# A change to a kernel

A Trainium2 kernel in raw Bass. Each change is traced through the code before it is run; then its result is given, and at the end why.

## The inputs

The reference program's inputs, by name, type and shape:

~~~text
x: float32 [8, 256, 128]
ctx_1024: float32 [8, 256, 128]
mask_BxSxS2_bf1: bool [8, 256, 256]
L0_attn_mem: float32 [64, 128]
L0_attn_wq: float32 [128, 128]
L0_attn_wk: float32 [128, 128]
L0_attn_wv: float32 [128, 128]
L0_attn_wo: float32 [128, 128]
L0_attn_w1: float32 [512, 128]
L0_attn_b1: float32 [512]
L0_attn_w2: float32 [128, 512]
L0_attn_b2: float32 [128]
L0_attn_lin1: float32 [128, 128]
L0_attn_lin2: float32 [128, 128]
L0_attn_alpha: float32 []
L0_attn_theta: float32 []
L0_xattn_wq: float32 [128, 128]
L0_xattn_bq: float32 [128]
L0_xattn_wk: float32 [128, 128]
L0_xattn_bk: float32 [128]
L0_xattn_wv: float32 [128, 128]
L0_xattn_bv: float32 [128]
L0_xattn_wo: float32 [128, 128]
L0_xattn_bo: float32 [128]
L0_ffn_router_w: float32 [8, 128]
L0_ffn_w1: float32 [8, 128, 512]
L0_ffn_w2: float32 [8, 512, 128]
L1_attn_W_Q: float32 [128, 128]
L1_attn_W_K: float32 [128, 128]
L1_attn_W_V: float32 [128, 128]
L1_xattn_igate_w: float32 [8, 384]
L1_xattn_igate_b: float32 [8]
L1_xattn_fgate_w: float32 [8, 384]
L1_xattn_fgate_b: float32 [8]
L1_xattn_out_w: float32 [128]
L1_ffn_gate_w: float32 [8, 128]
L1_ffn_gate_b: float32 [8]
L1_ffn_expert_w: float32 [8, 128, 128]
L1_ffn_expert_b: float32 [8, 128]
~~~

## The kernel

This version passes the check below. Parts that the changes do not touch are left out, as marked.

~~~python
from contextlib import ExitStack
import concourse.bass as bass
from concourse import mybir
F32 = mybir.dt.float32
BF16 = mybir.dt.bfloat16
U8 = mybir.dt.uint8
U32 = mybir.dt.uint32
ALU = mybir.AluOpType
ACT = mybir.ActivationFunctionType
AX = mybir.AxisListType
P = 128
B, S, D = 8, 256, 128
NB = 2
STEPS = B // NB
T = NB * S
NC = T // P
QC = S // P
M = 64
KW = M + S
HID = 512
FC = HID // P
H0, DH0 = 4, 32
WIN = 64
KB = P + WIN
H1, DH1 = 16, 8
# ... lines 26 to 29 left out
NEG = -float(2 ** 100)
TERMS = [(0, 0), (0, 1), (0, 2), (1, 0), (1, 1), (2, 0)]
class Signal:
    def __init__(self, sem, per=1, primed=0):
        self.sem, self.per, self.primed = sem, per, primed
    def at(self, step, n=None):
        return self.sem, step * self.per + (self.per if n is None else n) + self.primed
    def before(self, step):
        return self.sem, step * self.per + self.primed
    def prime(self, eng):
        eng.sem_inc(self.sem, self.primed)
# ... lines 41 to 43 left out
class Chain:
    def __init__(self, eng, links, step):
        self.eng, self.links, self.step, self.n = eng, links, step, 0
    def link(self, ins, apart=None):
        self.n += 1
        ins.then_inc(self.links.sem, 1)
        if apart:
            wait_apart(self.eng, apart, *self.links.at(self.step, self.n))
        else:
            self.eng.wait_ge(*self.links.at(self.step, self.n))
    def close(self):
        assert self.n == self.links.per, (self.links.sem, self.n)
def decoder_kernel(nc, a, out, parts_dram):
    with ExitStack() as ctx:
        def sb(name, shape, dt=F32, scope=ctx):
            return scope.enter_context(nc.sbuf_tensor(name, shape, dt))
        def signal(name, per=1, primed=0):
            return Signal(ctx.enter_context(nc.semaphore(name)), per, primed)
        bank = [ctx.enter_context(nc.psum_tensor(f"bank{i}", [P, 512], F32)) for i in range(8)]
        square = ["L0_attn_wqT", "L0_attn_wkT", "L0_attn_wvT", "L0_attn_woT", "L0_attn_lin1T", "L0_attn_lin2T",
# ... lines 64 to 66 left out
        w1T = sb("w1T", [P, HID])
        w2 = sb("w2", [P, HID])
        w2T = sb("w2T", [P, FC, P])
        w1T_new = sb("w1T_new", [P, HID])
        w2T_new = sb("w2T_new", [P, FC, P])
        b1 = sb("b1", [P, FC])
        b1_new = sb("b1_new", [P, FC])
        b2 = sb("b2", [P, 1])
        b2_new = sb("b2_new", [P, 1])
        b1_rows = sb("b1_rows", [P, HID])
# ... lines 77 to 79 left out
        moe_w2 = sb("moe_w2", [P, E, FC, P])
# ... lines 81 to 84 left out
        gates_w = sb("gates_w", [P, 3, 40])
# ... lines 86 to 91 left out
        ident = sb("ident", [P, P])
        ident_b = sb("ident_b", [P, P], BF16)
        ones = sb("ones", [P, P])
        ones_b = sb("ones_b", [P, P], BF16)
        before_b = sb("before_b", [P, P], BF16)
        future_b = sb("future_b", [P, P], BF16)
        past_b = sb("past_b", [P, P], BF16)
        window = sb("window", [P, KB])
        mem_mask = sb("mem_mask", [M, M])
        head_sel = sb("head_sel", [96, H1, P], BF16)
        row_sel = sb("row_sel", [96, P], BF16)
        iota_e = sb("iota_e", [P, E])
        minus_half = sb("minus_half", [P, 32])
        vT_all = sb("vT_all", [P, STEPS * T])
        hT = sb("hT", [P, FC, T + M])
# ... lines 107 to 122 stand in the diff
        exp_a = signal("exp_a", NU)
        norm_a = signal("norm_a", NU)
        pT_a = signal("pT_a", NU)
        pTa_copied = signal("pTa_copied", NU)
        pTb_copied = signal("pTb_copied", NU)
        pv_a = signal("pv_a", NU)
        oT_copied = signal("oT_copied", 2)
        swa_ready = signal("swa_ready", 2)
        vT_copied = signal("vT_copied", 2)
        zT_a = signal("zT_a", FC + 1)
        hT_a = signal("hT_a", 2 * FC)
        pred_a = signal("pred_a", 1)
# ... lines 135 to 152 stand in the diff
        q_stack = sb("q_stack", [P, H1 // 2, T], BF16)
        k_stack = sb("k_stack", [P, H1 // 2, 2, T], BF16)
        v_aug = sb("v_aug", [P, NC, H1, 32])
        neg_max = sb("neg_max", [96, S], BF16)
        seen = sb("seen", [P, E])
# ... lines 158 to 164 left out
        x_in_used = signal("x_in_used", primed=1)
        ctx_used = signal("ctx_used", primed=1)
        zT_b = signal("zT_b", FC)
        hT_b = signal("hT_b", FC)
# ... lines 169 to 193 left out
        XU = NB * H1
# ... lines 195 to 260 left out
        xin = sb("xin", [P, NB, KW], scope=scope_a)
        xtok = sb("xtok", [P, NC + 1, P], scope=scope_a)
        qT_mem = sb("qT_mem", [P, M], scope=scope_a)
        kpad = sb("kpad", [P, H0, NB, KW], scope=scope_a)
        stats = sb("stats", [P, 2, 16], scope=scope_a)
        oT = sb("oT", [P, T + M], scope=scope_a)
        vT_mem = sb("vT_mem", [P, M], scope=scope_a)
        eT = sb("eT", [P, T + M], scope=scope_a)
        etok = sb("etok", [P, NC + 1, P], scope=scope_a)
        grad1 = sb("grad1", [P, HID], scope=scope_a)
        grad2 = sb("grad2", [P, HID], scope=scope_a)
        dz_sum = sb("dz_sum", [P, HID], scope=scope_a)
        e_sum = sb("e_sum", [P, P], scope=scope_a)
        stage = ExitStack()
        qT = sb("qT", [P, T], scope=stage)
        vtok = sb("vtok", [P, NB, 3, P], scope=stage)
# ... lines 277 to 281 left out
        zt = sb("zt", [P, 2, HID], scope=stage)
        sg = sb("sg", [P, 2, HID], scope=stage)
        ht = sb("ht", [P, 2, HID], scope=stage)
        sl = sb("sl", [P, 2, HID], scope=stage)
        dz = sb("dz", [P, 2, HID], scope=stage)
# ... lines 287 to 331 left out
        mx = sb("mx", [P, QC, H1], scope=stage)
# ... lines 333 to 336 left out
        stage.close()
        stage = ExitStack()
        he = sb("he", [P, 2, FC, T], scope=stage)
        stage.close()
# ... lines 341 to 347 left out
        stage.close()
# ... lines 349 to 367 left out
        stage.close()
        stage = ExitStack()
        fb_row = sb("fb_row", [1, 1, E * P], scope=stage)
        fb_m = sb("fb_m", [1, E * P], BF16, scope=stage)
        stage.close()
        scope_b.close()
        block = ctx.enter_context(nc.Block())
# ... lines 375 to 380 stand in the diff
            (w1T[:], a["L0_attn_w1T"]), (w2[:], a["L0_attn_w2"]),
            (w2T[:], a["L0_attn_w2T"].rearrange("(k p) d -> p k d", p=P)),
            (b1[:], a["L0_attn_b1_cols"]),
            (b2[:], a["L0_attn_b2"].unsqueeze(1)),
            (b1_rows[:], a["L0_attn_b1"].partition_broadcast(P)),
            (rate[:, 0:1], a["L0_attn_alpha"].partition_broadcast(P)),
            (rate[:, 1:2], a["L0_attn_theta"].partition_broadcast(P)),
            (xtok[0:M, NC, :], a["L0_attn_mem"]),
            (xin[:, 0, 0:M], a["L0_attn_memT"]),
            (xin[:, 1, 0:M], a["L0_attn_memT"]),
        ]
        late_w = [
# ... lines 393 to 405 left out
            (gates_w[:, :, 0:8], a["L1_xattn_igate_wT"].rearrange("(j p) e -> p j e", p=P)),
            (gates_w[:, :, 32:40], a["L1_xattn_fgate_wT"].rearrange("(j p) e -> p j e", p=P)),
        ]
        late_loaded = signal("late_loaded")
        @block.sync
        def _(sp):
            out_saved.prime(sp)
# ... lines 413 to 421 stand in the diff
                sp.wait_ge(*x_in_used.before(i))
                sp.dma_start(xT_in[:], a["xT"][:, rows]).then_inc(b_x_loaded.sem, 16)
                sp.dma_start(x_in[:], a["x"].rearrange("b s d -> (b s) d")[rows, :].rearrange("(c p) d -> p c d", p=P)).then_inc(b_x_loaded.sem, 16)
                sp.wait_ge(*ctx_used.before(i))
                sp.dma_start(ctxT[:], a["ctxT"][:, rows]).then_inc(b_ctx_loaded.sem, 16)
                sp.dma_start(ctx_tok[:], a["ctx_1024"].rearrange("b s d -> (b s) d")[rows, :].rearrange("(c p) d -> p c d", p=P)).then_inc(b_ctx_loaded.sem, 16)
                sp.dma_start(mask_q[:], a["mask_BxSxS2_bf1"].rearrange("b q k -> (b q) k")[rows, :].rearrange("(c p) k -> p c k", p=P)).then_inc(b_ctx_loaded.sem, 16)
                sp.dma_start(mask_k[:], a["maskT"].rearrange("b k q -> (b k) q")[rows, :].rearrange("(c p) q -> p c q", p=P)).then_inc(b_ctx_loaded.sem, 16)
                for h in range(H2):
                    r = slice(DH2 * h, DH2 * h + DH2)
                    sp.dma_start(kpad2[r, h, :], a["ctxT"][r, rows]).then_inc(b_ctx_loaded.sem, 16)
                for n, (ready, parts, stacked) in enumerate([(k_parts_ready, k_parts, k_stacked), (q_parts_ready, q_parts, q_stacked)]):
                    sp.wait_ge(*ready.at(i))
                    sp.dma_start(parts_dram[n].rearrange("j d t -> d j t"), parts[:]).then_inc(parts_saved.sem, 16)
                    sp.wait_ge(*parts_saved.at(i, 16 * (n + 1)))
                    for s in range(2):
                        for r, term in enumerate(TERMS):
                            src = parts_dram[n, term[1 - n]].rearrange("(p s d) t -> s d p t", s=2, d=DH1)[s]
                            dst = slice(64 * s + DH1 * r, 64 * s + DH1 * (r + 1))
                            sp.dma_start(k_stack[dst, :, s, :] if n == 0 else q_stack[dst, :, :], src).then_inc(stacked.sem, 16)
                sp.wait_ge(*x_norm.at(i))
                sp.dma_start(out.rearrange("b s d -> (b s) d")[rows, :].rearrange("(c p) d -> p c d", p=P), Y[:]).then_inc(out_saved.sem, 16)
            sp.wait_ge(*out_saved.before(STEPS))
# ... lines 445 to 460 stand in the diff
            pool.iota(iota_e[:], pattern=[[1, E]], base=0, channel_multiplier=0, allow_small_or_imprecise_dtypes=True)
# ... lines 462 to 497 stand in the diff
                    else:
                        pool.wait_ge(*bias_summed.at(i, c))
                    if c == 0:
# ... lines 501 to 507 stand in the diff
                    pool.tensor_tensor(rstd[:], var_eps[:], minus_half[:, 0:NC], ALU.pow).then_inc(rstd_ready.sem, 1)
                wait_apart(pool, passed, *b_ctx_loaded.at(i))
                pool.tensor_scalar(add_q[:], mask_q[:], -1.0, -NEG, ALU.add, ALU.mult)
                pool.tensor_scalar(add_k[:], mask_k[:], -1.0, -NEG, ALU.add, ALU.mult).then_inc(masks_ready.sem, 1)
                rsqrt(1)
                pool.wait_ge(*kh_ready.at(i))
                pool_chain = Chain(pool, pool_b, i)
                pool_chain.link(pool.tensor_tensor(kr[:], kf[:], k_parts[:, 0, :], ALU.subtract), passed)
                pool_chain.link(pool.tensor_copy(k_parts[:, 1, :], kr[:]))
                pool.tensor_tensor(k_parts[:, 2, :], kr[:], k_parts[:, 1, :], ALU.subtract).then_inc(k_parts_ready.sem, 1)
# ... lines 518 to 524 left out
                pool.tensor_scalar(v2_aug[:, :, :, 0:DH2], ctx_tok[:].rearrange("p c (h d) -> p c h d", h=H2), float(DH2) ** -0.5, None, ALU.mult).then_inc(v2_ready.sem, 1)
                pool.wait_ge(*var2_ready.at(i))
                pool.tensor_tensor(hrs[:], hm[:, 2, :], minus_half[:, 0:NC * H2], ALU.pow).then_inc(rstd2_ready.sem, 1)
                rsqrt(5)
                rsqrt(6)
# ... lines 530 to 536 stand in the diff
            pe.matmul(bank[1][:, M:2 * M], w["L0_attn_wkT"][:], xin[:, 0, 0:M], start=True, stop=True).then_inc(mem_qk.sem, 1)
# ... lines 538 to 555 stand in the diff
                        pe.wait_ge(*max_a.at(i, u - 1))
                    for h in range(H0):
                        dst = s_banks(u)[h // 2]
                        col = (h % 2) * KB
                        if c is None:
                            last = pe.matmul(dst[0:M, col:col + M], qT_mem[:], kpad[:, h, 0, 0:M], start=True, stop=True)
                        else:
                            last = pe.matmul(dst[:, col:col + KB], qT[:, b * S + c * P:b * S + (c + 1) * P],
                                             kpad[:, h, b, c * P:c * P + KB], start=True, stop=True)
                    last.then_inc(scores_a.sem, 1)
                def transposes(u):
                    b, c = units[u]
                    if u == 0:
                        pe.wait_ge(*v_copied.at(i))
# ... lines 570 to 574 left out
                    for h in range(H0):
                        if c is None:
                            last = pe.transpose(bank[3][0:M, h * P:h * P + M], probs[0:M, s, h, 0:M], ident[0:M, 0:M])
                        else:
                            pe.transpose(bank[3][:, h * P:(h + 1) * P], probs[:, s, h, 0:P], ident[:])
                            last = pe.transpose(bank[4][0:WIN, h * P:(h + 1) * P], probs[:, s, h, P:KB], ident[:])
                    last.then_inc(pT_a.sem, 1)
                def outputs(u):
                    b, c = units[u]
# ... lines 584 to 586 left out
                    for h in range(H0):
                        r = slice(DH0 * h, DH0 * h + DH0)
                        if c is None:
                            last = pe.matmul(bank[1][r, 0:M], vtok[0:M, 0, 0, r], probsT_a[0:M, s, h * P:h * P + M], start=True, stop=True)
                        else:
                            dst = bank[7][r, (b * QC + c) * P:(b * QC + c + 1) * P]
                            pe.matmul(dst, vtok[:, b, c, r], probsT_a[:, s, h * P:(h + 1) * P], start=True, stop=False)
# ... lines 594 to 613 stand in the diff
                pe.wait_ge(*hT_a.at(i))
                for k in range(FC):
                    pe.matmul(bank[3][:], w2T[:, k, :], hT[:, k, 0:T], start=(k == 0), stop=(k == FC - 1))
                for k in range(FC):
                    last = pe.matmul(bank[4][:, 0:M], w2T[:, k, :], hT[:, k, T:T + M], start=(k == 0), stop=(k == FC - 1))
                last.then_inc(pred_a.sem, 1)
                pe.wait_ge(*e_ready.at(i))
                for c in range(NC):
                    pe.transpose(bank[7][:, c * P:(c + 1) * P], eT[:, c * P:(c + 1) * P], ident[:])
                pe.transpose(bank[1][0:M, 0:P], eT[:, T:T + M], ident[:]).then_inc(eT_tr.sem, 1)
                pe.wait_ge(*vT_copied.at(i))
                pe.wait_ge(*etok_copied.at(i))
                def z_and_dh(c):
                    n = P if c < NC else M
                    zb, db = zd_banks(c)
                    if c >= 2:
                        pe.wait_ge(*dz_ready.at(i, c - 1))
                    x_c = xin[:, c // QC, M + (c % QC) * P:M + (c % QC + 1) * P] if c < NC else xin[:, 0, 0:M]
                    pe.matmul(zb[0:n], x_c, w1T[:], start=True, stop=True)
# ... lines 633 to 638 stand in the diff
                    pe.matmul(bank[0][:], xtok[0:n, c, :], dz[0:n, s], start=(c == 0), stop=(c == NC))
                    pe.matmul(bank[3][:], etok[0:n, c, :], ht[0:n, s], start=(c == 0), stop=(c == NC)).then_inc(grads_ready.sem, 1)
                    if c + 2 <= NC:
                        z_and_dh(c + 2)
            pe.wait_ge(*grads_added.before(STEPS))
            pe.wait_ge(*bias_summed.before(STEPS))
            for k in range(FC):
                pe.matmul(bank[1][:, k:k + 1], dz_sum[:, k * P:(k + 1) * P], ones[:, 0:1], start=True, stop=True)
            pe.matmul(bank[1][:, FC:FC + 1], e_sum[:], ones[:, 0:1], start=True, stop=True)
            for k in range(FC):
                last = pe.transpose(bank[4][:, k * P:(k + 1) * P], grad2[:, k * P:(k + 1) * P], ident[:])
# ... lines 650 to 652 left out
            pe.wait_ge(late_loaded.sem, 16 * len(late_w))
            with pe.Fori(0, STEPS) as i:
                def x_transpose(n):
                    pe.wait_ge(*x_norm.at(i, n))
                    for c in range(NC):
                        last = pe.transpose(bank[7][:, c * P:(c + 1) * P], X[:, c, :], ident[:])
# ... lines 659 to 661 left out
                pe.wait_ge(*f_added.before(i))
                for k in range(FC):
                    pe.matmul(bank[4 + k][:], w1T_new[:, k * P:(k + 1) * P], xT_in[:], start=True, stop=True).then_inc(zT_b.sem, 1)
                for k in range(FC):
                    pe.wait_ge(*hT_b.at(i, k + 1))
                    last = pe.matmul(bank[2][:], w2T_new[:, k, :], hT[:, k, 0:T], start=(k == 0), stop=(k == FC - 1))
                last.then_inc(out_mem.sem, 1)
                pe.matmul(bank[3][:], w["L0_attn_lin1T"][:], vT_all[:, bass.ds(i * T, T)], start=True, stop=True).then_inc(lin1.sem, 1)
# ... lines 670 to 672 left out
                for c in range(NC):
                    last = pe.transpose(bank[5][:, c * P:(c + 1) * P], g1[:, c * P:(c + 1) * P], ident[:])
# ... lines 675 to 686 left out
                for b in range(NB):
                    for h in range(H1):
                        n = b * H1 + h
                        if h >= 4:
                            pe.wait_ge(*s_read.at(i, n - 3))
                        elif b > 0:
                            pe.wait_ge(*exp_ready.at(i, n - H1 + 13))
# ... lines 694 to 698 left out
                    pe.wait_ge(*s_read.at(i, (b + 1) * H1))
# ... lines 700 to 705 left out
                    def scores_T(h):
# ... lines 707 to 709 left out
                        for c in range(QC):
                            dst = bank[4 + h % 4][:, c * S:(c + 1) * S]
# ... lines 712 to 716 left out
                    def values(g):
                        pe.wait_ge(*exp_ready.at(i, b * H1 + 4 * g + 4))
# ... lines 719 to 753 left out
                def down(e):
                    pe.wait_ge(*he_ready.at(i, (e + 1) * FC))
# ... lines 756 to 810 left out
                for c in range(NC):
                    pe.transpose(bank[1][:, c * H2:(c + 1) * H2], ga[:, c * P:(c + 1) * P], ident[0:H2, 0:H2])
                for c in range(NC):
                    last = pe.transpose(bank[1][:, 32 + c * H2:32 + (c + 1) * H2], gm[:, c * P:(c + 1) * P], ident[0:H2, 0:H2])
# ... lines 815 to 817 left out
                def exponents(n):
# ... lines 819 to 822 left out
                    for lo, q0, width, c in ((0, b * S, S, 0), (S, b * S + P, P, 1)):
                        pe.matmul(eb[:, lo:lo + width], head_sel[:, h, :], neg_pm[:, q0:q0 + width], start=True, stop=False)
                        pe.matmul(eb[:, lo:lo + P], ident_b[:], past_b[:], start=False, stop=True)
# ... lines 826 to 842 left out
                for b in range(NB):
# ... lines 844 to 846 left out
                    for c in range(QC):
                        for g in range(2):
                            last = pe.transpose(bank[b][:, (c * 2 + g) * P:(c * 2 + g + 1) * P], o5[:, b, g, c * P:(c + 1) * P], ident[:])
# ... lines 850 to 855 left out
                for n in range(FU):
                    c, half = n // 2, n % 2
                    if n >= 4:
                        pe.wait_ge(*f_act.at(i, n - 3))
                    pe.matmul(bank[4 + n % 4][:], XT[:, c * P:(c + 1) * P], ffn_w[:, half * 512:(half + 1) * 512], start=True, stop=False)
# ... lines 861 to 899 stand in the diff
                chain = Chain(act, act_a, i)
                for c in range(NC + 1):
# ... lines 902 to 908 stand in the diff
            with act.Fori(0, STEPS) as i:
                def x_copy(n):
                    act.wait_ge(*x_tr.at(i, n))
                    act.copy(XT[:], bank[7][:]).then_inc(xt_ready.sem, 1)
                for k in range(FC):
                    act.wait_ge(*zT_b.at(i, k + 1))
                    act.activation(hT[:, k, 0:T], bank[4 + k][:], ACT.Silu, bias=b1_new[:, k:k + 1]).then_inc(hT_b.sem, 1)
# ... lines 916 to 920 left out
                act.activation(kf[:], bank[1][:], ACT.Identity, bias=x_bk[:, 0:1]).then_inc(kf_ready.sem, 1)
                act.wait_ge(*kf_ready.at(i))
                act.copy(k_parts[:, 0, :], kf[:]).then_inc(kh_ready.sem, 1)
                x_copy(1)
                for b in range(NB):
                    for h in range(H1):
                        n = b * H1 + h
# ... lines 928 to 932 left out
                    for half in range(2):
# ... lines 934 to 936 left out
                        act.copy(o_heads[:, 2 * half:2 * half + 2, :], bank[half][:].rearrange("p (g q) -> p g q", g=2)).then_inc(o_copied.sem, 1)
                act.wait_ge(*o_tok_tr.at(i))
                act.copy(o_T[:], bank[0][:]).then_inc(o_T_ready.sem, 1)
# ... lines 940 to 942 left out
                for n in range(E * FC):
                    e, k = n // FC, n % FC
# ... lines 945 to 947 left out
                    act.activation(he[:, e % 2, k, :], bank[4 + n % 4][:], ACT.Silu).then_inc(he_ready.sem, 1)
                x_copy(3)
                act.wait_ge(*qkv_c.at(i))
                act.copy(aq[:], bank[0][:]).then_inc(aq_ready.sem, 1)
                act.copy(av[:], bank[2][:].rearrange("p (c d) -> p c d", c=NC)).then_inc(aq_ready.sem, 1)
                scale = float(D) ** -0.5
                for b in range(NB):
                    act.wait_ge(*amax_ready.at(i, b + 1))
                    act.activation(ap[:, b, 0, :], bank[4 + b][:, 0:P], ACT.Exp, bias=ast[:, 1, 2 * b:2 * b + 1], scale=scale,
                                   accum_out=ast[:, 2, 2 * b:2 * b + 1])
                    act.activation(ap[:, b, 1:3, :], bank[4 + b][:, P:3 * P].rearrange("p (j k) -> p j k", j=2), ACT.Exp,
                                   bias=ast[:, 1, 2 * b + 1:2 * b + 2], scale=scale,
                                   accum_out=ast[:, 2, 2 * b + 1:2 * b + 2]).then_inc(aexp_ready.sem, 1)
                for b in range(NB):
                    act.wait_ge(*apT_ready.at(i, b + 1))
                    act.copy(apT[:, b, :], bank[6 + b][:, 0:3 * P]).then_inc(apT_copied.sem, 1)
# ... lines 964 to 967 left out
                act.activation(gl[:], cs[:], ACT.Ln, bias=1.0).then_inc(ln_ready.sem, 1)
                act.wait_ge(*cols_ready.at(i))
                act.copy(a_col[:], bank[1][:, 0:32].rearrange("p (c h) -> p c h", c=NC)).then_inc(cols_copied.sem, 1)
                act.activation(em_col[:], bank[1][:, 32:64].rearrange("p (c h) -> p c h", c=NC), ACT.Exp, scale=-1.0).then_inc(cols_copied.sem, 1)
                act.wait_ge(*cols_copied.at(i, 1))
                for n in range(MU):
# ... lines 974 to 977 left out
                    act.activation(decay[:, n % 2, 0:S], bank[4 + n % 2][:, 0:S], ACT.Exp, bias=a_col[:, b * QC, h:h + 1])
                    act.activation(decay[:, n % 2, S:S + P], bank[4 + n % 2][:, S:S + P], ACT.Exp, bias=a_col[:, b * QC + 1, h:h + 1]).then_inc(decay_ready.sem, 1)
                for b in range(NB):
                    act.wait_ge(*pv2_ready.at(i, 2 * b + 2))
                    act.copy(o5[:, b], bank[2 + b][:].rearrange("p (g q) -> p g q", g=2)).then_inc(o5_copied.sem, 1)
# ... lines 983 to 986 left out
                    act.wait_ge(*f_ready.at(i, n + 1))
                    if n >= 2:
                        act.wait_ge(*f_added.at(i, n - 1))
                    act.activation(gl_act[:, n % 2], bank[4 + n % 4][:], ACT.Gelu).then_inc(f_act.sem, 1)
        @block.vector
# ... lines 992 to 998 stand in the diff
                for b in range(NB):
                    last = dve.tensor_copy(kpad[r, h, b, 0:M], bank[1][r, M:2 * M])
            last.then_inc(mem_k_done.sem, 1)
# ... lines 1002 to 1011 stand in the diff
                    if u >= 2:
                        dve.wait_ge(*pT_a.at(i, u - 1))
                    wait_apart(dve, passed, *scores_a.at(i, u + 1))
                    mask = mem_mask if c is None else window
                    for h in range(H0):
                        src = s_banks(u)[h // 2][0:n, (h % 2) * KB:(h % 2) * KB + keys]
                        last = dve.tensor_tensor_reduce(probs[0:n, s, h, 0:keys], src, mask[0:n, 0:keys], 1.0, NEG,
# ... lines 1019 to 1038 stand in the diff
                dve.wait_ge(*pred_a.at(i))
# ... lines 1040 to 1058 stand in the diff
                chain.close()
            dve.tensor_scalar(rate[:, 2:3], rate[:, 0:1], -1.0, 1.0, ALU.mult, ALU.add)
            dve.tensor_scalar(rate[:, 3:4], rate[:, 1:2], -1.0, None, ALU.mult).then_inc(upd_dve.sem, 1)
            dve.wait_ge(upd_dve.sem, 1)
            dve.wait_ge(*upd_pe.at(0))
            pairs = [(w1T_new[:], w1T[:], grad1[:]),
                     (w2T_new[:].rearrange("p k d -> p (k d)"), w2T[:].rearrange("p k d -> p (k d)"), bank[4][:]),
                     (b1_new[:], b1[:], bank[1][:, 0:FC]), (b2_new[:], b2[:], bank[1][:, FC:FC + 1])]
# ... lines 1067 to 1073 left out
            dve.wait_ge(late_loaded.sem, 16 * len(late_w))
            pro = Chain(dve, dve_pro, 0)
            pro.link(dve.tensor_copy(fb_parts[0:1, :], ffn_b[:]))
            pro.link(dve.tensor_tensor(fb_row[:, 0], ffn_b[:], fb_parts[0:1, :], ALU.subtract))
            pro.link(dve.tensor_copy(fb_m[:], fb_row[:, 0]))
            dve.tensor_copy(fb_parts[32:33, :], fb_m[:])
            dve.tensor_tensor(fb_parts[64:65, :], fb_row[:, 0], fb_m[:], ALU.subtract).then_inc(fb_ready.sem, 1)
            with dve.Fori(0, STEPS) as i:
                chain = Chain(dve, dve_b, i)
                def layernorm(n, dst):
# ... lines 1084 to 1091 left out
                    for c in range(NC):
                        last = dve.tensor_scalar(dst[:, c, :], R[:, c, :], mv[:, c, 0:1], rstd[:, c:c + 1], ALU.subtract, ALU.mult)
# ... lines 1094 to 1097 left out
                dve.scalar_tensor_tensor(g1[:], g1[:], 1.0, vT_all[:, bass.ds(i * T, T)], ALU.add, ALU.mult)
# ... lines 1099 to 1107 left out
                dve.tensor_tensor(v_aug[:, :, :, 0:DH1], bank[2][:].rearrange("p (c h d) -> p c h d", c=NC, h=H1),
                                  x_bv_rows[:].rearrange("p (h d) -> p h d", h=H1).unsqueeze(1).to_broadcast([P, NC, H1, DH1]), ALU.add).then_inc(v_aug_ready.sem, 1)
# ... lines 1110 to 1114 left out
                dve.tensor_tensor(q_parts[:, 2, :], qr[:], q_parts[:, 1, :], ALU.subtract).then_inc(q_parts_ready.sem, 1)
                dve.wait_ge(*masks_ready.at(i))
                for b in range(NB):
                    if b > 0:
                        dve.wait_ge(*mx_tr.at(i, b))
                    for h in range(H1):
                        wait_apart(dve, passed, *s_ready.at(i, b * H1 + h + 1))
# ... lines 1122 to 1132 left out
                    dve.tensor_tensor(neg_max[64:64 + H1, :], neg_r[:], neg_m[:], ALU.subtract).then_inc(neg_max_ready.sem, 1)
# ... lines 1134 to 1153 left out
                dve.tensor_tensor(share[:, 0, :], top[:, :, 1], top[:, :, 0], ALU.subtract).then_inc(share_diff.sem, 1)
# ... lines 1155 to 1217 left out
                dve.tensor_tensor(neg_pm[64:72, :], gi[:], pb2[:], ALU.subtract).then_inc(neg_pm_ready.sem, 1)
# ... lines 1219 to 1226 left out
                for b in range(NB):
                    src = bank[b][:].rearrange("p (c h j) -> p c h j", c=QC, h=H2)
# ... lines 1229 to 1234 left out
                for b in range(NB):
                    src = bank[b][:].rearrange("p (c h j) -> p c h j", c=QC, h=H2)
# ... lines 1237 to 1287 left out
                dve.wait_ge(*out_saved.before(i))
# ... lines 1289 to 1298 left out
def kernel(**inputs):
# ... lines 1300 to 1320 left out
    parts_dram = nc.dram_tensor("parts_dram", (2, 3, D, T), _mybir.dt.bfloat16, kind="Internal").ap()
# ... lines 1322 to 1324 left out
~~~

## The check

Each version is built for the chip and then run in the instruction-level simulator with its race detector on. The run must end, and the outputs must be finite and agree with the reference within bounds. A version can fail by a data race, a semaphore race, a deadlock, NaN or inf, wrong values, a read of memory that it has not written, or a refusal by the build. The simulator fills memory that was never written with NaN and refuses most reads of bytes that still belong to an earlier tile.

## Change 1, to the kernel above

~~~diff
--- before.py
+++ after.py
@@ -107,16 +107,21 @@
         load_w = signal("load_w", 16)
         passed = signal("passed")
         const_ready = signal("const_ready")
-        pool_zero = signal("pool_zero", 14)
+        zeros_made = signal("zeros_made", 6)
+        masks_made = signal("masks_made", 11)
+        sums_zero = signal("sums_zero")
         dve_pro = signal("dve_pro", 3)
-        x_loaded = signal("x_loaded", 32)
+        xin_loaded = signal("xin_loaded", 16)
+        xtok_loaded = signal("xtok_loaded", 16)
         mem_qk = signal("mem_qk")
         mem_q_done = signal("mem_q_done")
         mem_k_done = signal("mem_k_done")
-        qkv_ready = signal("qkv_ready")
+        qk_ready = signal("qk_ready")
+        v_ready = signal("v_ready")
         q_copied = signal("q_copied", 1)
         v_copied = signal("v_copied", 6)
-        k_copied = signal("k_copied", H0)
+        k_copied = signal("k_copied", 2)
+        k_copied_too = signal("k_copied_too", 2)
         NU = NB * QC + 1
         scores_a = signal("scores_a", NU)
         max_a = signal("max_a", NU)
@@ -135,18 +140,15 @@
         e_ready = signal("e_ready", 1)
         eT_tr = signal("eT_tr", 1)
         etok_copied = signal("etok_copied", 2)
-        zd_ready = signal("zd_ready", NC + 1)
+        zd_ready = signal("zd_ready", NC + 1, primed=1)
         z_biased = signal("z_biased", NC + 1)
         sg_ready = signal("sg_ready", NC + 1)
-        h_ready = signal("h_ready", NC + 1)
-        slope_ready = signal("slope_ready", NC + 1)
         dz_ready = signal("dz_ready", NC + 1)
         bias_summed = signal("bias_summed", NC + 1, primed=1)
         grads_ready = signal("grads_ready", NC + 1, primed=1)
         grads_added = signal("grads_added", 1, primed=1)
-        dve_a = signal("dve_a", 2 * NU + 1)
+        dve_a = signal("dve_a", 2 * NU + 1 + 3 * (NC + 1))
         act_a = signal("act_a", NC + 1)
-        pool_a = signal("pool_a", 2 * (NC + 1))
         upd_pe = signal("upd_pe")
         upd_dve = signal("upd_dve")
         updated = signal("updated")
@@ -375,6 +377,8 @@
         units = [(b, c) for b in range(NB) for c in range(QC)] + [(0, None)]
         def s_banks(u):
             return (bank[5], bank[6]) if u % 2 == 0 else (bank[0], bank[2])
+        v_banks = (bank[4], bank[7])
+        mlp_banks = (bank[5], bank[6], bank[3], bank[4])
         def zd_banks(c):
             return (bank[5], bank[6]) if c % 2 == 0 else (bank[4], bank[2])
         loads_w = [(w[n][:], a[n]) for n in square] + [
@@ -413,9 +417,10 @@
             for dst, src in loads_w:
                 sp.dma_start(dst, src).then_inc(load_w.sem, 16)
             with sp.Fori(0, STEPS) as i:
+                sp.wait_ge(*zd_ready.before(i))
+                sp.dma_start(xin[:, :, M:KW], a["xT"][:, bass.ds(i * T, T)].rearrange("d (b t) -> d b t", b=NB)).then_inc(xin_loaded.sem, 16)
                 sp.wait_ge(*grads_ready.before(i))
-                sp.dma_start(xin[:, :, M:KW], a["xT"][:, bass.ds(i * T, T)].rearrange("d (b t) -> d b t", b=NB)).then_inc(x_loaded.sem, 16)
-                sp.dma_start(xtok[:, 0:NC, :], a["x"].rearrange("b s d -> (b s) d")[bass.ds(i * T, T), :].rearrange("(c p) d -> p c d", p=P)).then_inc(x_loaded.sem, 16)
+                sp.dma_start(xtok[:, 0:NC, :], a["x"].rearrange("b s d -> (b s) d")[bass.ds(i * T, T), :].rearrange("(c p) d -> p c d", p=P)).then_inc(xtok_loaded.sem, 16)
             sp.wait_ge(*updated.at(0))
             with sp.Fori(0, STEPS) as i:
                 rows = bass.ds(i * T, T)
@@ -445,16 +450,23 @@
         @block.gpsimd
         def _(pool):
             bias_summed.prime(pool)
-            for t in (ones, dz_sum, e_sum, grad1, grad2):
-                pool.memset(t[:], 1.0 if t is ones else 0.0)
-            pool.memset(gates_w[:], 0.0)
-            pool.memset(kpad[:], 0.0)
+            def select(made, tile, op, fill, base, pattern, channel):
+                made.link(pool.affine_select(out=tile, in_=tile, compare_op=op, fill=fill, base=base,
+                                             pattern=pattern, channel_multiplier=channel))
+            made = Chain(pool, zeros_made, 0)
+            made.link(pool.memset(kpad[:], 0.0))
             pool.memset(ident[:], 0.0)
+            pool.memset(window[:], 0.0)
+            made.link(pool.memset(mem_mask[:], 0.0))
+            select(made, ident[:], ALU.not_equal, 1.0, 0, [[-1, P]], 1)
+            select(made, mem_mask[:], ALU.is_ge, NEG, 0, [[-1, M]], 1)
+            select(made, window[:], ALU.is_gt, NEG, 0, [[1, KB]], -1)
+            select(made, window[:], ALU.is_ge, NEG, WIN, [[-1, KB]], 1)
+            made.close()
+            pool.memset(ones[:], 1.0).then_inc(const_ready.sem, 1)
             pool.memset(future_b[:], 0.0)
             pool.memset(past_b[:], 0.0)
             pool.memset(before_b[:], 1.0)
-            pool.memset(window[:], 0.0)
-            pool.memset(mem_mask[:], 0.0)
             pool.memset(head_sel[:], 0.0)
             pool.memset(row_sel[:], 0.0)
             pool.memset(minus_half[:], -0.5)
@@ -462,36 +474,23 @@
             for t in (q_stack, k_stack, neg_max, neg_pm, kpad2, v_aug, v2_aug, seen, fb_parts):
                 pool.memset(t[:], 0.0)
             pool.memset(ones8[:], 1.0)
-            made = Chain(pool, pool_zero, 0)
+            made = Chain(pool, masks_made, 0)
             made.link(pool.memset(ones_b[:], 1.0))
             pool.memset(v_aug[:, :, :, DH1:DH1 + 1], 1.0)
             pool.memset(v2_aug[:, :, :, DH2:DH2 + 1], float(DH2) ** -0.5)
-            for dst, src in late_w:
-                pool.dma_start(dst, src).then_inc(late_loaded.sem, 16)
-            def select(tile, op, fill, base, pattern, channel):
-                made.link(pool.affine_select(out=tile, in_=tile, compare_op=op, fill=fill, base=base,
-                                             pattern=pattern, channel_multiplier=channel))
-            select(ident[:], ALU.not_equal, 1.0, 0, [[-1, P]], 1)
-            select(future_b[:], ALU.is_ge, NEG, 0, [[-1, P]], 1)
-            select(past_b[:], ALU.is_ge, NEG, 0, [[1, P]], -1)
-            select(before_b[:], ALU.is_gt, 0.0, 0, [[1, P]], -1)
-            select(mem_mask[:], ALU.is_ge, NEG, 0, [[-1, M]], 1)
-            select(window[:], ALU.is_gt, NEG, 0, [[1, KB]], -1)
-            select(window[:], ALU.is_ge, NEG, WIN, [[-1, KB]], 1)
+            select(made, future_b[:], ALU.is_ge, NEG, 0, [[-1, P]], 1)
+            select(made, past_b[:], ALU.is_ge, NEG, 0, [[1, P]], -1)
+            select(made, before_b[:], ALU.is_gt, 0.0, 0, [[1, P]], -1)
             for part in range(3):
                 rows = slice(32 * part, 32 * part + H1)
-                select(head_sel[rows], ALU.not_equal, 1.0, 0, [[-1, H1], [0, P]], 1)
-                select(row_sel[32 * part:32 * part + 1], ALU.not_equal, 1.0, 0, [[0, P]], 1)
+                select(made, head_sel[rows], ALU.not_equal, 1.0, 0, [[-1, H1], [0, P]], 1)
+                select(made, row_sel[32 * part:32 * part + 1], ALU.not_equal, 1.0, 0, [[0, P]], 1)
+            made.link(pool.tensor_copy(ident_b[:], ident[:]))
             made.close()
-            pool.tensor_copy(ident_b[:], ident[:]).then_inc(const_ready.sem, 1)
+            pool.wait_ge(*sums_zero.at(0))
             with pool.Fori(0, STEPS) as i:
-                chain = Chain(pool, pool_a, i)
                 for c in range(NC + 1):
                     n, s = (P if c < NC else M), c % 2
-                    pool.wait_ge(*h_ready.at(i, c + 1))
-                    chain.link(pool.tensor_tensor(sl[0:n, s], sg[0:n, s], ht[0:n, s], ALU.mult))
-                    chain.link(pool.tensor_tensor(sl[0:n, s], sg[0:n, s], sl[0:n, s], ALU.subtract))
-                    pool.tensor_tensor(sl[0:n, s], sl[0:n, s], ht[0:n, s], ALU.add).then_inc(slope_ready.sem, 1)
                     pool.wait_ge(*dz_ready.at(i, c + 1))
                     if c == 0:
                         pool.wait_ge(*etok_copied.at(i))
@@ -501,7 +500,6 @@
                         pool.wait_ge(*bias_summed.before(i))
                     pool.tensor_tensor(e_sum[0:n], e_sum[0:n], etok[0:n, c, :], ALU.add)
                     pool.tensor_tensor(dz_sum[0:n], dz_sum[0:n], dz[0:n, s], ALU.add).then_inc(bias_summed.sem, 1)
-                chain.close()
             with pool.Fori(0, STEPS) as i:
                 def rsqrt(n):
                     pool.wait_ge(*var_ready.at(i, n))
@@ -530,7 +528,8 @@
                 pool_chain.close()
         @block.tensor
         def _(pe):
-            grads_ready.prime(pe)
+            for primed in (grads_ready, zd_ready):
+                primed.prime(pe)
             pe.wait_ge(load_w.sem, 16 * len(loads_w))
             pe.wait_ge(*const_ready.at(0))
             pe.matmul(bank[1][:, 0:M], w["L0_attn_wqT"][:], xin[:, 0, 0:M], start=True, stop=True)
@@ -538,18 +537,17 @@
             pe.wait_ge(*mem_q_done.at(0))
             pe.wait_ge(*mem_k_done.at(0))
             with pe.Fori(0, STEPS) as i:
-                pe.wait_ge(*x_loaded.at(i))
-                pe.wait_ge(*grads_added.before(i))
-                pe.wait_ge(*bias_summed.before(i))
-                pe.matmul(bank[0][:], w["L0_attn_wqT"][:], xin[:, :, M:KW], start=True, stop=True)
-                pe.matmul(bank[2][:], w["L0_attn_wkT"][:], xin[:, :, M:KW], start=True, stop=True)
+                pe.wait_ge(*xin_loaded.at(i))
+                pe.matmul(bank[5][:], w["L0_attn_wqT"][:], xin[:, :, M:KW], start=True, stop=True)
+                pe.matmul(bank[6][:], w["L0_attn_wkT"][:], xin[:, :, M:KW], start=True, stop=True).then_inc(qk_ready.sem, 1)
                 for b in range(NB):
                     for j, (k0, n) in enumerate([(0, P), (P, P), (2 * P, M)]):
-                        last = pe.matmul(bank[3 + b][0:n, j * P:(j + 1) * P], xin[:, b, k0:k0 + n],
+                        last = pe.matmul(v_banks[b][0:n, j * P:(j + 1) * P], xin[:, b, k0:k0 + n],
                                          w["L0_attn_wvT"][:], start=True, stop=True)
-                last.then_inc(qkv_ready.sem, 1)
+                last.then_inc(v_ready.sem, 1)
                 pe.wait_ge(*q_copied.at(i))
                 pe.wait_ge(*k_copied.at(i))
+                pe.wait_ge(*k_copied_too.at(i))
                 def scores(u):
                     b, c = units[u]
                     if u >= 2:
@@ -594,20 +592,20 @@
                             last = pe.matmul(dst, vtok[0:WIN, b, c + 1, r], probsT_b[:, s, h * P:(h + 1) * P], start=False, stop=True)
                     last.then_inc(pv_a.sem, 1)
                 scores(0)
+                pe.wait_ge(*grads_added.before(i))
+                pe.wait_ge(*bias_summed.before(i))
                 scores(1)
                 for u in range(NU):
                     transposes(u)
                     if u + 2 < NU:
                         scores(u + 2)
                     outputs(u)
+                pe.wait_ge(*max_a.at(i))
+                for k in range(FC):
+                    pe.matmul(mlp_banks[k][:], w1T[:, k * P:(k + 1) * P], xin[:, :, M:KW], start=True, stop=True).then_inc(zT_a.sem, 1)
                 pe.wait_ge(*oT_copied.at(i))
-                pe.wait_ge(*max_a.at(i))
                 pe.matmul(bank[0][:], w["L0_attn_woT"][:], oT[:, 0:T], start=True, stop=True).then_inc(swa_ready.sem, 1)
                 pe.matmul(bank[2][:, 0:M], w["L0_attn_woT"][:], oT[:, T:T + M], start=True, stop=True).then_inc(swa_ready.sem, 1)
-                for k in range(FC):
-                    if k >= 2:
-                        pe.wait_ge(*hT_a.at(i, k - 1))
-                    pe.matmul(bank[5 + k % 2][:], w1T[:, k * P:(k + 1) * P], xin[:, :, M:KW], start=True, stop=True).then_inc(zT_a.sem, 1)
                 for k in range(FC):
                     last = pe.matmul(bank[1][:, M * (k + 1):M * (k + 2)], w1T[:, k * P:(k + 1) * P], xin[:, 0, 0:M], start=True, stop=True)
                 last.then_inc(zT_a.sem, 1)
@@ -633,6 +631,7 @@
                     pe.matmul(db[0:n], eT[:, c * P:c * P + n], w2[:], start=True, stop=True).then_inc(zd_ready.sem, 1)
                 z_and_dh(0)
                 z_and_dh(1)
+                pe.wait_ge(*xtok_loaded.at(i))
                 for c in range(NC + 1):
                     n, s = (P if c < NC else M), c % 2
                     pe.wait_ge(*dz_ready.at(i, c + 1))
@@ -861,39 +860,52 @@
                     pe.matmul(bank[4 + n % 4][:], row_sel[:], fb_parts[:, half * 512:(half + 1) * 512], start=False, stop=True).then_inc(f_ready.sem, 1)
         @block.scalar
         def _(act):
+            act.wait_ge(*sums_zero.at(0))
+            for dst, src in late_w:
+                act.dma_start(dst, src).then_inc(late_loaded.sem, 16)
             act.wait_ge(*mem_qk.at(0))
             act.copy(qT_mem[:], bank[1][:, 0:M]).then_inc(mem_q_done.sem, 1)
             with act.Fori(0, STEPS) as i:
-                act.wait_ge(*qkv_ready.at(i))
-                act.copy(qT[:], bank[0][:]).then_inc(q_copied.sem, 1)
+                act.wait_ge(*qk_ready.at(i))
+                act.copy(qT[:], bank[5][:]).then_inc(q_copied.sem, 1)
+                for h in range(2, H0):
+                    r = slice(DH0 * h, DH0 * h + DH0)
+                    act.copy(kpad[r, h, :, M:KW], bank[6][r].rearrange("p (b t) -> p b t", b=NB)).then_inc(k_copied_too.sem, 1)
+                act.wait_ge(*v_ready.at(i))
                 for b in range(NB):
                     for j, n in enumerate([P, P, M]):
-                        act.copy(vtok[0:n, b, j, :], bank[3 + b][0:n, j * P:(j + 1) * P]).then_inc(v_copied.sem, 1)
-                for u, (b, c) in enumerate(units):
-                    n, keys, s = (M, M, u % 2) if c is None else (P, KB, u % 2)
+                        act.copy(vtok[0:n, b, j, :], v_banks[b][0:n, j * P:(j + 1) * P]).then_inc(v_copied.sem, 1)
+                def exponentials(u):
+                    n, keys, s = (M, M, u % 2) if units[u][1] is None else (P, KB, u % 2)
                     act.wait_ge(*max_a.at(i, u + 1))
                     for h in range(H0):
                         last = act.activation(probs[0:n, s, h, 0:keys], probs[0:n, s, h, 0:keys], ACT.Exp,
                                               bias=stats[0:n, s, 4 + h:5 + h], scale=float(DH0) ** -0.5,
                                               accum_out=stats[0:n, s, 8 + h:9 + h])
                     last.then_inc(exp_a.sem, 1)
+                exponentials(0)
+                exponentials(1)
+                for u, (b, c) in enumerate(units):
+                    s = u % 2
                     act.wait_ge(*pT_a.at(i, u + 1))
                     if c is None:
                         act.copy(probsT_a[0:M, s].rearrange("p (h q) -> p h q", h=H0)[:, :, 0:M],
                                  bank[3][0:M].rearrange("p (h q) -> p h q", h=H0)[:, :, 0:M]).then_inc(pTa_copied.sem, 1)
                     else:
                         act.copy(probsT_a[:, s], bank[3][:]).then_inc(pTa_copied.sem, 1)
+                    if u + 2 < NU:
+                        exponentials(u + 2)
                 act.wait_ge(*pv_a.at(i))
                 act.copy(oT[:, 0:T], bank[7][:]).then_inc(oT_copied.sem, 1)
                 act.copy(oT[:, T:T + M], bank[1][:, 0:M]).then_inc(oT_copied.sem, 1)
-                act.wait_ge(*swa_ready.at(i))
-                act.copy(vT_mem[:], bank[2][:, 0:M]).then_inc(vT_copied.sem, 1)
                 for k in range(FC):
                     act.wait_ge(*zT_a.at(i, k + 1))
-                    act.activation(hT[:, k, 0:T], bank[5 + k % 2][:], ACT.Silu, bias=b1[:, k:k + 1]).then_inc(hT_a.sem, 1)
+                    act.activation(hT[:, k, 0:T], mlp_banks[k][:], ACT.Silu, bias=b1[:, k:k + 1]).then_inc(hT_a.sem, 1)
                 act.wait_ge(*zT_a.at(i))
                 for k in range(FC):
                     act.activation(hT[:, k, T:T + M], bank[1][:, M * (k + 1):M * (k + 2)], ACT.Silu, bias=b1[:, k:k + 1]).then_inc(hT_a.sem, 1)
+                act.wait_ge(*swa_ready.at(i))
+                act.copy(vT_mem[:], bank[2][:, 0:M]).then_inc(vT_copied.sem, 1)
                 act.wait_ge(*eT_tr.at(i))
                 act.copy(etok[:, 0:NC, :], bank[7][:].rearrange("p (c d) -> p c d", c=NC)).then_inc(etok_copied.sem, 1)
                 act.copy(etok[0:M, NC, :], bank[1][0:M, 0:P]).then_inc(etok_copied.sem, 1)
@@ -902,7 +914,7 @@
                     n, s = (P if c < NC else M), c % 2
                     act.wait_ge(*z_biased.at(i, c + 1))
                     if c >= 2:
-                        act.wait_ge(*slope_ready.at(i, c - 1))
+                        act.wait_ge(*dz_ready.at(i, c - 1))
                     chain.link(act.activation(sg[0:n, s], zt[0:n, s], ACT.Tanh, scale=0.5))
                     act.activation(sg[0:n, s], sg[0:n, s], ACT.Copy, scale=0.5, bias=0.5).then_inc(sg_ready.sem, 1)
                 chain.close()
@@ -992,7 +1004,10 @@
         def _(dve):
             for primed in (grads_added, f_added, x_in_used, ctx_used):
                 primed.prime(dve)
-            dve.wait_ge(*pool_zero.at(0, 1))
+            for t in (gates_w, dz_sum, e_sum, grad1, grad2):
+                last = dve.memset(t[:], 0.0)
+            last.then_inc(sums_zero.sem, 1)
+            dve.wait_ge(*zeros_made.at(0, 1))
             dve.wait_ge(*mem_q_done.at(0))
             for h in range(H0):
                 r = slice(DH0 * h, DH0 * h + DH0)
@@ -1002,10 +1017,10 @@
             dve.wait_ge(*const_ready.at(0))
             with dve.Fori(0, STEPS) as i:
                 chain = Chain(dve, dve_a, i)
-                dve.wait_ge(*qkv_ready.at(i))
-                for h in range(H0):
+                dve.wait_ge(*qk_ready.at(i))
+                for h in range(2):
                     r = slice(DH0 * h, DH0 * h + DH0)
-                    dve.tensor_copy(kpad[r, h, :, M:KW], bank[2][r].rearrange("p (b t) -> p b t", b=NB)).then_inc(k_copied.sem, 1)
+                    dve.tensor_copy(kpad[r, h, :, M:KW], bank[6][r].rearrange("p (b t) -> p b t", b=NB)).then_inc(k_copied.sem, 1)
                 def maxima(u):
                     b, c = units[u]
                     n, keys, s = (M, M, u % 2) if c is None else (P, KB, u % 2)
@@ -1019,20 +1034,26 @@
                                                         ALU.add, ALU.max, stats[0:n, s, h:h + 1])
                     chain.link(last)
                     dve.tensor_scalar(stats[0:n, s, 4:8], stats[0:n, s, 0:4], -float(DH0) ** -0.5, None, ALU.mult).then_inc(max_a.sem, 1)
-                maxima(0)
-                for u, (b, c) in enumerate(units):
-                    n, keys, s = (M, M, u % 2) if c is None else (P, KB, u % 2)
-                    if u + 1 < NU:
-                        maxima(u + 1)
+                def normalise(u):
+                    n, keys, s = (M, M, u % 2) if units[u][1] is None else (P, KB, u % 2)
                     dve.wait_ge(*exp_a.at(i, u + 1))
                     chain.link(dve.reciprocal(stats[0:n, s, 12:16], stats[0:n, s, 8:12]))
                     dve.tensor_tensor(probs[0:n, s, :, 0:keys], probs[0:n, s, :, 0:keys],
                                       stats[0:n, s, 12:16].unsqueeze(2).to_broadcast([n, H0, keys]), ALU.mult).then_inc(norm_a.sem, 1)
+                maxima(0)
+                maxima(1)
+                normalise(0)
+                for u, (b, c) in enumerate(units):
+                    s = u % 2
                     dve.wait_ge(*pT_a.at(i, u + 1))
                     if c is None:
                         dve.memset(probsT_b[:, s, 0:1], 0.0).then_inc(pTb_copied.sem, 1)
                     else:
                         dve.tensor_copy(probsT_b[:, s], bank[4][0:WIN]).then_inc(pTb_copied.sem, 1)
+                    if u + 2 < NU:
+                        maxima(u + 2)
+                    if u + 1 < NU:
+                        normalise(u + 1)
                 dve.wait_ge(*swa_ready.at(i, 1))
                 dve.tensor_copy(vT_all[:, bass.ds(i * T, T)], bank[0][:]).then_inc(vT_copied.sem, 1)
                 dve.wait_ge(*vT_copied.at(i))
@@ -1040,19 +1061,23 @@
                 dve.scalar_tensor_tensor(eT[:, 0:T], bank[3][:], b2[:, 0:1], vT_all[:, bass.ds(i * T, T)], ALU.add, ALU.subtract)
                 chain.link(dve.scalar_tensor_tensor(eT[:, T:T + M], bank[4][:, 0:M], b2[:, 0:1], vT_mem[:], ALU.add, ALU.subtract))
                 dve.tensor_scalar(eT[:, T:T + M], eT[:, T:T + M], float(NB), None, ALU.mult).then_inc(e_ready.sem, 1)
+                def biased(c):
+                    n, s = (P if c < NC else M), c % 2
+                    dve.wait_ge(*zd_ready.at(i, c + 1))
+                    dve.tensor_tensor(zt[0:n, s], zd_banks(c)[0][0:n], b1_rows[0:n], ALU.add).then_inc(z_biased.sem, 1)
+                biased(0)
                 for c in range(NC + 1):
                     n, s = (P if c < NC else M), c % 2
-                    zb, db = zd_banks(c)
-                    dve.wait_ge(*zd_ready.at(i, c + 1))
+                    if c < NC:
+                        biased(c + 1)
+                    dve.wait_ge(*sg_ready.at(i, c + 1))
                     if c >= 2:
                         dve.wait_ge(*grads_ready.at(i, c - 1))
-                        dve.wait_ge(*slope_ready.at(i, c - 1))
                         dve.wait_ge(*bias_summed.at(i, c - 1))
-                    dve.tensor_tensor(zt[0:n, s], zb[0:n], b1_rows[0:n], ALU.add).then_inc(z_biased.sem, 1)
-                    dve.wait_ge(*sg_ready.at(i, c + 1))
-                    dve.tensor_tensor(ht[0:n, s], zt[0:n, s], sg[0:n, s], ALU.mult).then_inc(h_ready.sem, 1)
-                    dve.wait_ge(*slope_ready.at(i, c + 1))
-                    dve.tensor_tensor(dz[0:n, s], db[0:n], sl[0:n, s], ALU.mult).then_inc(dz_ready.sem, 1)
+                    chain.link(dve.tensor_tensor(ht[0:n, s], zt[0:n, s], sg[0:n, s], ALU.mult))
+                    chain.link(dve.scalar_tensor_tensor(sl[0:n, s], sg[0:n, s], -1.0, ht[0:n, s], ALU.add, ALU.mult))
+                    chain.link(dve.tensor_tensor(sl[0:n, s], sg[0:n, s], sl[0:n, s], ALU.subtract))
+                    dve.tensor_tensor(dz[0:n, s], zd_banks(c)[1][0:n], sl[0:n, s], ALU.mult).then_inc(dz_ready.sem, 1)
                 dve.wait_ge(*grads_ready.at(i))
                 dve.tensor_tensor(grad1[:], grad1[:], bank[0][:], ALU.add)
                 dve.tensor_tensor(grad2[:], grad2[:], bank[3][:], ALU.add).then_inc(grads_added.sem, 1)
~~~

### Trace

**Step 1. The hunks in order.**
- Signals: `pool_zero` splits into `zeros_made` (6), `masks_made` (11), `sums_zero`; `x_loaded` into `xin_loaded`, `xtok_loaded`; `qkv_ready` into `qk_ready`, `v_ready`; `k_copied` (2) plus `k_copied_too` (2).
- `zd_ready` gets `primed=1`; `h_ready`, `slope_ready`, `pool_a` go; `dve_a` grows by 15.
- `v_banks` = banks 4, 7; `mlp_banks` = banks 5, 6, 3, 4.
- SP: the `xin` load waits on `zd_ready`, the `xtok` load on `grads_ready`.
- Pool: the prologue becomes two chains, `const_ready` moves to the `ones` memset, the late DMAs, five memsets and the slope arithmetic leave.
- PE: primes `zd_ready`; Q and K go to banks 5, 6; `grads_added` and `bias_summed` waits move after `scores(0)`; the z matmuls move up; `xtok_loaded` wait added.
- ACT: issues `late_w`, copies K heads 2 and 3 from bank 6, exponentials run ahead, the `vT_mem` copy moves down.
- DVE: five memsets, K heads 0 and 1, reordered softmax, slope arithmetic.

**Step 2. Counts.** NC = 4, QC = 2, NU = 5, STEPS = 4. `zeros_made`: two memset links and four selects, 6. `masks_made`: 1 + 3 + 6 + 1 = 11. `dve_a`: 5 in `maxima`, 5 in `normalise`, 1 for `eT`, 3 × 5 = 15, total 26 = 2·5 + 1 + 15. The builder assertions hold.

`zd_ready.at(i, n)` is 5i + n + 1. After the prime and c + 1 increments the value is 5i + c + 2, which is `at(i, c + 1)`. `before(i)` is 1, 6, 11, 16 for i = 0 to 3: the prime, then the last `z_and_dh(4)` of the previous step.

**Step 3. The earlier `xin` load.** Can it overwrite columns still read? The printed readers of `xin[:, :, M:KW]` are matmuls, the last being `pe.matmul(zb[0:n], x_c, w1T[:], ...)` at c = 3. The Trainium skill, TensorE: Matmul & The Clock Gate, states that matmuls start and end in program order, so the increment in `z_and_dh(4)` follows them all. `xtok` is guarded by `grads_ready.before(i)` for the write and `xtok_loaded.at(i)` for the read. Each semaphore has one DMA in flight per step.

**Step 4. Bank 6, read by two engines.** After `qk_ready`, DVE reads `bank[6][r]` for h = 0, 1, partitions 0-63; ACT reads h = 2, 3, partitions 64-127. The Trainium skill, PSUM — Partial Sum Buffer, states that engines collide per bank and 32-partition quadrant, and that different quadrants run clean. These are quadrants 0-1 against 2-3. ACT's partition starts, 64 and 96, match on input and output. ACT's `kpad` writes follow the Pool memset through `mem_qk`, which PE raises after `const_ready`. `scores(0)` rewrites banks 5 and 6 only after `q_copied`, `k_copied`, `k_copied_too`.

**Step 5. Banks at the top of step i ≥ 1, without `grads_added`.** Banks 5 and 6 were last read at c = 4 by `biased(4)` and the `dz` multiply; bank 4 at c = 3 by `biased(3)`. PE executed `pe.wait_ge(*dz_ready.at(i, c + 1))` for c = 4 in the previous step, and that DVE instruction is the `dz` multiply itself, which comes after linked waits that follow the two `biased` reads. Bank 7 was read by the `etok` copy, covered by `etok_copied.at(i)`. Banks 0 and 3, read by the gradient adds, are next written by `scores(1)` and `transposes(0)`, both after the moved wait. `transposes(0)` writes bank 4 and `outputs(0)` bank 7 after `v_copied.at(i)`.

One doubt stays: `qT`, `vtok` and `zt`…`dz` all have `scope=stage` as printed, but lines 277 to 281 and 287 to 331 are left out, so aliasing with Pool's `dz` read cannot be settled. As printed they are separate tensors.

**Step 6. The softmax pipeline, for deadlock.** PE: S0, S1, T0, S2, O0, T1, S3, O1, T2, S4, O2, T3, O3, T4, O4. DVE: M0, M1, N0, then copy(u), M(u+2), N(u+1). ACT: E0, E1, then copy(u), E(u+2). T0 needs N0, which needs E0 and M0. S2 needs `max_a` 1. M2 needs `pT_a` 1 and `scores_a` 3, both available after S2. O0 needs the two copies, which wait only on `pT_a` 1. N1 needs E1, issued earlier. For u = 3, T3 needs N3, issued after copy(2) and M4, which needs S4, issued before O2. No cycle forms. The waits in lines 570-574 and 584-586 are left out.

Slot reuse: M2 writes `probs[:, 0]` after `pT_a.at(i, 1)`, which follows N0. E2 rewrites `stats[..., 8:12]` after `max_a` 3, past the linked reciprocal of N0.

**Step 7. The moved z matmuls.** After `outputs(4)` and `max_a.at(i)`, PE writes banks 5, 6, 3, 4. Banks 5 and 6 were read by M4, covered by `max_a` 5. Banks 3 and 4 are read by ACT's and DVE's copies for u = 4; for the memory unit DVE does only a memset, and its last bank 4 read is u = 3. `outputs(u)` reads `probsT_a` and `probsT_b`; its waits stand in the omitted lines 584-586, and both signals count NU per step, including the memset for u = 4. The `pred` matmuls into banks 3 and 4 follow `hT_a.at(i)`, after all Silu reads. The bank 1 matmuls follow `oT_copied.at(i)`. ACT's order, oT copies, Silu, `swa_ready`, agrees with PE's. Bank 2 is rewritten by `z_and_dh(1)` after `vT_copied.at(i)`.

**Step 8. The backward chain on DVE.** `sl = (sg − 1)·ht`, then `sl = sg − sl = sg − sg·ht + ht`, equal to the old three Pool operations. `biased(c + 1)` writes `zt[s]` after iteration c − 1's linked `ht` multiply and after `sg_ready` for c − 1, which follows ACT's linked Tanh read. `biased(2)` needs `z_and_dh(2)`, issued by PE after `dz_ready` 1, produced in iteration 0: satisfied. `ht` and `dz` writes at c = 2, 3 and 4 wait on `grads_ready` and `bias_summed` at c − 1. ACT's `sg` write waits on `dz_ready.at(i, c - 1)`. All SBUF inputs start at partition 0 and `dz` has one PSUM input.

**Step 9. Prologue.** `sums_zero` rides on the last DVE memset, `grad2`. The `gates_w` memset precedes it on the FIFO queue, and ACT waits before the DMA. The `grad1` add comes after many linked waits. Pool waits on `sums_zero` before touching the sums. `ident`, `window`, `mem_mask` are linked before `const_ready`.

What `const_ready` no longer covers, among others: `q_stack`, `k_stack`, `ident_b`, masks, `fb_parts`, `kpad2`. Pool waits on `masks_made` to 11 before its loop; PE waits `bias_summed.before(STEPS)`, then raises `upd_pe`, which DVE waits on, and SP waits on `updated`. Those readers are ordered. The `stage` tensors `v_aug`, `q_stack` are allocated before `scope_a`; where `neg_pm`, `kpad2`, `v2_aug` are allocated is left out.

The late DMAs now come from ACT, which cannot cast; the Trainium skill, DMA: Bandwidth & Descriptors, ties casting to GpSimd. The printed destinations `gates_w` and `moe_w2` are F32; lines 393-405 are left out.

**Step 10. Weighing.** No printed line shows a certain fault. The open risks are a cast among the unseen `late_w` entries, memsets aliasing phase A now running past `const_ready`, and the shared bank 6 read. The riskiest new access is that read, closed by `range(2)` against `range(2, H0)` and `pe.wait_ge(*k_copied_too.at(i))`. The forecast is a pass; a data race would be the likeliest failure.

Verdict before the run: it passes the check (chance of passing: 66 in 100).

### Result

The version passed the check.

## Why change 1 passed

A near version failed with a data race:

~~~text
PsumBankConflict: PSUM bank conflict (core 0): Activation READ(bank1) and the earlier PE WRITE(bank1) both use PSUM bank 1, partitions 0-31, and nothing orders them: the earlier instruction is PE instruction #110 and engine Activation is only synchronized with PE instructions through #102.
Prior Instruction I-590 :  PE Matmult out=[dt.float32@bank1_set+256:[[512, 128], [1, 64]]] in=[dt.float32@xin_set:[[640, 128], [1, 64]], dt.float32@w1T_set+384:[[512, 128], [1, 128]]] start_tensor_calc=True stop_tensor_calc=True tile_size=(128, 128) tile_position=(0, 0)  update:S[zT_a]++1
[cut]
~~~

From that version to this one:

~~~diff
--- before.py
+++ after.py
@@ -604,10 +604,10 @@
                 for k in range(FC):
                     pe.matmul(mlp_banks[k][:], w1T[:, k * P:(k + 1) * P], xin[:, :, M:KW], start=True, stop=True).then_inc(zT_a.sem, 1)
+                pe.wait_ge(*oT_copied.at(i))
+                pe.matmul(bank[0][:], w["L0_attn_woT"][:], oT[:, 0:T], start=True, stop=True).then_inc(swa_ready.sem, 1)
+                pe.matmul(bank[2][:, 0:M], w["L0_attn_woT"][:], oT[:, T:T + M], start=True, stop=True).then_inc(swa_ready.sem, 1)
                 for k in range(FC):
                     last = pe.matmul(bank[1][:, M * (k + 1):M * (k + 2)], w1T[:, k * P:(k + 1) * P], xin[:, 0, 0:M], start=True, stop=True)
                 last.then_inc(zT_a.sem, 1)
-                pe.wait_ge(*oT_copied.at(i))
-                pe.matmul(bank[0][:], w["L0_attn_woT"][:], oT[:, 0:T], start=True, stop=True).then_inc(swa_ready.sem, 1)
-                pe.matmul(bank[2][:, 0:M], w["L0_attn_woT"][:], oT[:, T:T + M], start=True, stop=True).then_inc(swa_ready.sem, 1)
                 pe.wait_ge(*hT_a.at(i))
                 for k in range(FC):
~~~

The weakest place was PSUM bank 1 after the z matmuls were moved up. ACT reads it with `act.copy(oT[:, T:T + M], bank[1][:, 0:M])`, ordered after PE only by `pv_a.at(i)`. PE then writes `bank[1][:, M * (k + 1):M * (k + 2)]` for k = 0 to 3, columns 64 to 319 on all 128 partitions.

The columns are disjoint, but that is no protection. The rule is the one cited in step 4: two engines on one bank and 32-partition quadrant collide even at different addresses.

The line that keeps it right is `pe.wait_ge(*oT_copied.at(i))`, standing ahead of the bank 1 loop. `oT_copied` counts 2 per step, and the second increment rides on the bank 1 copy. The kernel before the change had the same order.

The near version placed the bank 1 loop ahead of that wait. Its message names I-590, a PE write at `bank1_set+256` with `w1T_set+384` and `update:S[zT_a]`: the k = 3 matmul, since 64 × 4 = 256 and 3 × 128 = 384. The ACT instruction is cut from the message, which says only that ACT is synchronized with PE through #102, before #110. The code leaves the `oT` copy: the `qT_mem` copy ends before PE enters the loop, the Silu reads of bank 1 wait on `zT_a.at(i)`, and the `etok` copy waits on `eT_tr.at(i)`. By the page cited in step 4 such an overlap raises an error on a chip; that was not run.

The trace in hindsight. Step 7 decided it: "The bank 1 matmuls follow `oT_copied.at(i)`", given one line although it was the closest risk; step 10 ranked the bank 6 read higher. Step 9 has two slips that do not touch the outcome: `v_aug` and `q_stack` are not `stage` tensors, since they are allocated in the default scope `ctx`, and only `gates_w`, not `moe_w2`, is printed as a destination in `late_w`.

Steps 5, 6, 7 and 9 rested on left-out lines: the `stage` aliasing, the waits of `transposes` and `outputs`, the `late_w` entries and the allocation of `neg_pm`, `kpad2`, `v2_aug`. The pass settles these for the check: the build accepted the late DMAs from ACT, and no race was reported on the memsets or on bank 6. A run on a chip was not made.

To carry over. When matmuls are moved earlier in a raw Bass PE stream, check each destination bank for a pending ACT or DVE read in the same quadrants, even at other columns, and confirm that the wait on that read still precedes the first write.
